# A change to a kernel

A Trainium2 kernel in raw Bass. Each change is traced through the code before it is run; then its result is given, and at the end why.

## The inputs

From the reference program:

~~~python
kernel_name = 'mk_cond_seq_d2_seqx_r4_5f8fd4'
~~~

The reference program's inputs, by name, type and shape:

~~~text
x: float32 [128, 64, 256]
cond_1024: float32 [128, 256]
mask_BxS_bk1: bool [128, 64]
L0_cond_qkv_w: float32 [768, 256]
L0_cond_qkv_b: float32 [768]
L0_cond_proj_w: float32 [256, 256]
L0_cond_proj_b: float32 [256]
L0_cond_fc1_w: float32 [1024, 256]
L0_cond_fc1_b: float32 [1024]
L0_cond_fc2_w: float32 [256, 1024]
L0_cond_fc2_b: float32 [256]
L0_cond_ada_w: float32 [1536, 256]
L0_cond_ada_b: float32 [1536]
L1_cond_W_ada: float32 [256, 256]
L1_cond_b_ada: float32 [256]
L1_cond_ln1_g: float32 [256]
L1_cond_ln1_b: float32 [256]
L1_cond_Wqkv: float32 [3072, 256]
L1_cond_qn_g: float32 [64]
L1_cond_qn_b: float32 [64]
L1_cond_kn_g: float32 [64]
L1_cond_kn_b: float32 [64]
L1_cond_Wout: float32 [256, 1024]
L1_cond_mlp_g: float32 [256]
L1_cond_mlp_b: float32 [256]
L1_cond_Wgate: float32 [8, 256]
L1_cond_fc1s: float32 [8, 1024, 256]
L1_cond_b1s: float32 [8, 1024]
L1_cond_fc2s: float32 [8, 256, 1024]
L1_cond_b2s: float32 [8, 256]
~~~

## The kernel

This version passes the check below. Parts that the changes do not touch are left out, as marked.

~~~python
import numpy as np
import concourse.bass as bass
from concourse import mybir
from contextlib import ExitStack
F32 = mybir.dt.float32
BF16 = mybir.dt.bfloat16
I32 = mybir.dt.int32
U32 = mybir.dt.uint32
U8 = mybir.dt.uint8
F32R = mybir.dt.float32r
ALU = mybir.AluOpType
ACT = mybir.ActivationFunctionType
AX = mybir.AxisListType.X
P = 128
B, S, D = 128, 64, 256
TOK = B * S
NT = TOK // P
DC = D // P
H = 16
# ... lines 20 to 90 left out
    last = n - before - (n - before - first) % by
# ... lines 92 to 98 left out
def later(t):
    return not isinstance(t, int) or t > 0
# ... lines 101 to 103 left out
    return tensor.matmul(to, w_hi, x_hi, start=False, stop=stop)
def split_sum(tensor, to, w_hi, w_lo, x_hi, x_lo, start, stop):
    tensor.matmul(to, w_lo, x_hi, start=start, stop=False, skip_group_check=True)
    tensor.matmul(to, w_hi, x_lo, start=False, stop=False, skip_group_check=True)
    return tensor.matmul(to, w_hi, x_hi, start=False, stop=stop, skip_group_check=True)
class Mem:
    def __init__(self, nc, ctx):
        self.nc, self.ctx, self.sems = nc, ctx, []
    def sb(self, name, shape, dt=F32):
        return self.ctx.enter_context(self.nc.sbuf_tensor(name, shape, dt))
    def ps(self, name, cols):
        return self.ctx.enter_context(self.nc.psum_tensor(name, [P, cols], F32))
    def sem(self, name):
        self.sems.append(self.nc.alloc_semaphore(name))
        return self.sems[-1]
    def clear(self):
        self.nc.all_engine_barrier()
        self.nc.clear_and_free_semaphores(self.sems)
        self.nc.all_engine_barrier()
def attention0_phase(nc, a, g):
    with ExitStack() as ctx:
        m = Mem(nc, ctx)
        VB = 4
        T2 = 2 * P
        HV = HD0 + 1
        xhat = [m.sb(f"a0_xhat{q}", [P, D]) for q in range(2)]
        st = m.sb("a0_st", [P, 6])
        veps = m.sb("a0_veps", [P, 1])
        mv = [m.sb(f"a0_mv{q}", [P, 2]) for q in range(2)]
        rstd = [m.sb(f"a0_rstd{q}", [P, 1]) for q in range(2)]
        hT = m.sb("a0_hT", [P, DC, T2])
        h_hi, h_lo = (m.sb("a0_h_" + n, [P, 2, DC, T2], F32R) for n in ("hi", "lo"))
        qT = m.sb("a0_qT", [P, 2, DC, T2])
        kT = m.sb("a0_kT", [P, 2, DC, T2])
        kbd = m.sb("a0_kbd", [P, DC, 4, P])
        late = m.sb("a0_late", [P, 4 * D * VB])
        pr = m.sb("a0_p", [P, VB, H, S])
        mx = m.sb("a0_mx", [P, H])
        rs = m.sb("a0_rs", [P, H])
        PT = late[:, 0:H * P].rearrange("p (n j q) -> p n j q", n=2, j=H // 2)
        o_sb = m.sb("a0_o", [P, D])
        o_hi, o_lo = (m.sb("a0_o_" + n, [P, DC, P], F32R) for n in ("hi", "lo"))
        wp_hi, wp_lo = (m.sb("a0_wp_" + n, [P, DC, D], F32R) for n in ("hi", "lo"))
        gt = m.sb("a0_gate", [P, D])
        tmps = m.sb("a0_tmp", [P, 2 * D])
        tmp, tmp1 = tmps[:, 0:D], tmps[:, D:2 * D]
        w1, w2 = late[:, H * P:].rearrange("p (c m) -> p c m", c=DC), g.w_stage
        vbB = o_sb[:, :].rearrange("p (c q) -> p c q", c=DC)
        pbB = m.sb("a0_pbB", [P, D])
# ... lines 153 to 159 stand in the diff
        adab = m.sb("a0_adab", [P, 4 * DC])
        bada1, ln1b, shb = (m.sb("a0_" + n, [P, DC]) for n in ("bada1", "ln1b", "shb"))
        parts = [(g.sh_a, 0, 0), (g.sc_a, 1, 0), (g.sh_m, 3, 1), (g.sc_m, 4, 1)]
        jobs = [(tab, k, c, n) for n, (tab, k, _) in enumerate(parts) for c in range(DC)]
        jobs += [(g.sh_1, None, c, 4) for c in range(DC)]
        FIRST = 2 * DC
        b_q, b_k, b_vx = (m.ps("a0_b" + n, 4 * P) for n in ("q", "k", "vx"))
# ... lines 167 to 174 stand in the diff
                 "w_in w_hi w_lo own_hi own_lo vb vb_mm pb").split()
        s = {n: m.sem("a0_" + n) for n in names}
        ident = g.cst[:, C_ID:C_ID + P]
        wqkv_hi, wqkv_lo = g.own_hi, g.own_lo
        FEW = 4
        with nc.Block() as block:
            @block.sync
            def _(sp):
                AHEAD = 14
                def load_x(t):
                    if not isinstance(t, int) or t > 2 * FEW:
                        sp.wait_ge(s["x_in"], 16 * (t - 2 * FEW))
                    sp.dma_start(g.X[:, t, :], a["x"][t]).then_inc(s["x_in"], 16)
                def load_gates(t):
                    if later(t):
                        sp.wait_ge(s["p2"], t)
                    for b in range(2):
                        sp.dma_start(gt[b * S:(b + 1) * S, :],
                                     g.gate_dram[bass.ds(2 * t + b, 1), 0:D].to_broadcast([S, D]))\
                            .then_inc(s["gate"], 16)
                sp.dma_start(cT, a["condT"]).then_inc(s["in_c"], 16)
                sp.dma_start(wada[:, :, 0:2 * D], a["ada_w"][:, :, 0:2 * D]).then_inc(s["in_wada"], 16)
                sp.dma_start(adab[:, :], a["ada_b"]).then_inc(s["in_b"], 16)
                sp.dma_start(g.X[:, 0:FEW, :], a["x"][0:FEW].rearrange("t p d -> p t d")).then_inc(s["in_x0"], 16)
                sp.dma_start(g.wqkv0, a["qkv0_w"]).then_inc(s["in_wqkv"], 16)
                sp.dma_start(g.cst, a["consts"]).then_inc(s["in_consts"], 16)
                sp.dma_start(g.wproj0, a["proj0_w"]).then_inc(s["in_wproj"], 16)
                sp.dma_start(g.qkb0, a["qk0_b"]).then_inc(s["in_qk"], 16)
                sp.dma_start(mask_rows[:, :], a["maskT"]).then_inc(s["in_mask"], 16)
                for b in range(2):
                    sp.dma_start(mask_keys[b * S:(b + 1) * S, :, :],
                                 a["mask"][b:b + 1].to_broadcast([S, NT, S])).then_inc(s["in_mask"], 16)
                sp.dma_start(g.X[:, FEW:2 * FEW, :], a["x"][FEW:2 * FEW].rearrange("t p d -> p t d"))\
                    .then_inc(s["in_x1"], 16)
                sp.dma_start(wada[:, :, 2 * D:], a["ada_w"][:, :, 2 * D:]).then_inc(s["in_wada_rest"], 16)
                sp.dma_start(wada1, a["ada1_w"]).then_inc(s["in_wada_rest"], 16)
                sp.dma_start(bada1[:, :], a["ada1_b"]).then_inc(s["in_b1"], 16)
                sp.dma_start(ln1b[:, :], a["ln1_b"]).then_inc(s["in_b1"], 16)
                for j, k in enumerate((2, 5)):
                    sp.dma_start(gbias[:, j * D:(j + 1) * D],
                                 a["ada_row"][:, k * D:(k + 1) * D].to_broadcast([P, D])).then_inc(s["in_b1"], 16)
                sp.dma_start(g.vb0, a["v0_b"]).then_inc(s["in_vb"], 16)
                sp.dma_start(g.pb0, a["proj0_row"].to_broadcast([P, D])).then_inc(s["in_vb"], 16)
# ... lines 218 to 224 stand in the diff
                sp.dma_start(w1[:, :, :], a["fc1_0_w"]).then_inc(s["w_in"], 16)
                sp.wait_ge(s["own_lo"], 2)
                sp.wait_ge(s["vb_mm"], 1)
                sp.dma_start(w2[:, :, :], a["fc2_0_w"]).then_inc(s["w_in"], 16)
                with sp.Fori(1, NT - AHEAD + 1) as t:
                    load_x(t + AHEAD - 1)
                    load_gates(t)
                with sp.Fori(NT - AHEAD + 1, NT) as t:
                    load_gates(t)
                sp.wait_ge(s["in_ln1g"], 16)
            @block.scalar
            def _(act):
                def step(i, has, turn):
                    def turned_out(n):
                        act.wait_ge(s["pT"], 2 * (i - 4) + n + 1)
                        nc.scalar.copy(PT[:, turn % 2, 4 * n:4 * n + 4, :].rearrange("p j q -> p (j q)"),
                                       b_pt[:, :]).then_inc(s["pT_out"], 1)
                    if has(-4):
                        if has(-6):
                            act.wait_ge(s["o"], i - 5)
                        turned_out(0)
                    if has(-6):
                        act.wait_ge(s["oT"], i - 5)
                        nc.scalar.copy(o_hi[:, :, :], b_pj[:, D:2 * D].rearrange("p (c q) -> p c q", c=DC))\
                            .then_inc(s["o_hi"], 1)
                    if has(-1):
                        act.wait_ge(s["v"], i)
                        if isinstance(i, int) and i == 1:
                            act.wait_ge(s["cleared"], 4)
                        if has(-5):
                            act.wait_ge(s["o"], i - 4)
                        for r in range(2):
                            for b in range(2):
                                last = nc.scalar.copy(
                                    g.vm[r * S:(r + 1) * S, (turn - 1) % VB, b, :, r * HV:r * HV + HD0],
                                    b_vx[b * S:(b + 1) * S, r * P:(r + 1) * P].rearrange("p (j d) -> p j d", d=HD0))
                        last.then_inc(s["vm"], 1)
                    if has(-3):
                        act.wait_ge(s["shifted"], i - 2)
                        pa = pr[:, (turn - 3) % VB, :, :]
                        nc.scalar.activation(pa, pa, ACT.Exp, scale=SCALE0).then_inc(s["exped"], 1)
                    if has(3):
                        act.wait_ge(s["xT"], i + 4)
                        if has(1):
                            act.wait_ge(s["h_lo"], i + 2)
                        for c in range(DC):
                            for b in range(2):
                                col = bass.ds(2 * (i + 3) + b, 1)
                                at = (turn + 3) % 2 * P + b * S
# ... lines 274 to 280 left out
                    if has(-6):
                        act.wait_ge(s["proj"], i - 5)
                        if isinstance(i, int) and i == 6:
# ... lines 284 to 286 left out
                        nc.scalar.copy(tmp[:, :], b_pj[:, 0:D]).then_inc(s["proj_out"], 1)
                    if has(0) and turn % 2 == 0:
# ... lines 289 to 291 left out
                        for c in range(DC):
                            last = nc.scalar.activation(kT[:, turn // 2 % 2, c, :], b_k[:, c * T2:(c + 1) * T2],
                                                        ACT.Identity, bias=g.qkb0[:, DC + c:DC + c + 1])
                        last.then_inc(s["k_out"], 2)
                    if has(0) and turn % 2 == 1:
# ... lines 297 to 299 left out
                        for c in range(DC):
                            last = nc.scalar.activation(qT[:, turn // 2 % 2, c, :], b_q[:, c * T2:(c + 1) * T2],
                                                        ACT.Identity, bias=g.qkb0[:, c:c + 1])
                        last.then_inc(s["q_out"], 2)
                    if isinstance(i, int) and i == -1:
# ... lines 305 to 307 left out
                    if isinstance(i, int) and i == NT + 2:
                        act.wait_ge(s["w_in"], 32)
                        nc.scalar.copy(g.w1_hi, w1[:, :, :]).then_inc(s["w_hi"], 1)
                    if isinstance(i, int) and i == NT + 3:
                        nc.scalar.copy(g.w2_hi, w2[:, :, :]).then_inc(s["w_hi"], 1)
                act.wait_ge(s["in_c"], 16)
                nc.scalar.activation(sT, cT, ACT.Silu).then_inc(s["silu"], 1)
                act.wait_ge(s["in_wqkv"], 16)
                nc.scalar.copy(wqkv_hi, g.wqkv0).then_inc(s["own_hi"], 1)
                act.wait_ge(s["table_out"], FIRST)
# ... lines 318 to 320 left out
            def _(pool):
                def step(i, has, turn):
                    if has(-7):
# ... lines 324 to 326 left out
                        if isinstance(i, int) and i == 7:
                            pool.wait_ge(s["pb"], 1)
                        nc.gpsimd.tensor_tensor(tmp1[:, :], tmp[:, :], pbB[:, :], ALU.add).then_inc(s["p1"], 1)
                        pool.wait_ge(s["p1"], i - 6)
                        pool.wait_ge(s["gate"], 32 * (i - 6))
                        nc.gpsimd.tensor_tensor(tmp1[:, :], tmp1[:, :], gt[:, :], ALU.mult).then_inc(s["p2"], 1)
                        pool.wait_ge(s["p2"], i - 6)
                        nc.gpsimd.tensor_tensor(g.X[:, i - 7, :], g.X[:, i - 7, :], tmp1[:, :], ALU.add)\
                            .then_inc(s["res"], 1)
                    if has(2):
                        at = slice(turn % 2 * P, (turn % 2 + 1) * P)
                        pair = (turn + 2) // 2 % 2
                        pool.wait_ge(s["h_hi"], i + 3)
                        nc.gpsimd.tensor_tensor(h_lo[:, pair, :, at], hT[:, :, at], h_hi[:, pair, :, at].bitcast(F32),
                                                ALU.subtract).then_inc(s["h_lo"], 1)
                    if has(5):
                        pool.wait_ge(s["eps"], i + 6)
                        if has(3):
                            pool.wait_ge(s["xhat"], i + 4)
                        q = (turn + 5) % 2
                        nc.gpsimd.tensor_tensor(rstd[q][:, :], veps[:, :], g.mhalf[:, 0:1], ALU.pow)\
                            .then_inc(s["rstd"], 1)
                    if has(-1):
                        pool.wait_ge(s["k_out"], i)
                        if isinstance(i, int) and i == 1:
                            pool.wait_ge(s["in_consts"], 16)
                            pool.wait_ge(s["hidden"], 8)
                        if has(-2):
                            pool.wait_ge(s["s"], i - 1)
                        toks = slice((turn - 1) % 2 * P, ((turn - 1) % 2 + 1) * P)
                        for c in range(DC):
                            last = nc.gpsimd.tensor_tensor(
                                kbd[:, c, :, :],
                                kT[:, (turn - 1) // 2 % 2, c, toks].unsqueeze(1).to_broadcast([P, 4, P]),
                                g.cst[:, C_QUAD:C_QUAD + 4].unsqueeze(2).to_broadcast([P, 4, P]), ALU.mult)
                        last.then_inc(s["kbd"], 1)
                    if isinstance(i, int) and i == 1:
                        pool.wait_ge(s["own_hi"], 2)
                        nc.gpsimd.tensor_tensor(wp_lo[:, :, :], g.wproj0, wp_hi[:, :, :].bitcast(F32), ALU.subtract)\
                            .then_inc(s["own_lo"], 1)
                nc.gpsimd.memset(g.mhalf[:, :], -0.5).then_inc(s["cleared"], 1)
                nc.gpsimd.memset(g.vm[:, :, :, :, :], 0.0).then_inc(s["cleared"], 1)
                for r in range(2):
                    pool.wait_ge(s["cleared"], r + 2)
                    at = r * HV + HD0
                    nc.gpsimd.memset(g.vm[r * S:(r + 1) * S, :, :, :, at:at + 1], 1.0).then_inc(s["cleared"], 1)
                pool.wait_ge(s["cleared"], 4)
                pipeline_by(VB, pool, step, NT, 5, 7)
            @block.vector
            def _(dve):
# ... lines 377 to 390 stand in the diff
                def step(i, has, turn):
                    pa = pr[:, (turn - 2) % VB, :, :]
                    if has(-6):
                        dve.wait_ge(s["o_hi"], i - 5)
                        nc.vector.tensor_tensor(o_lo[:, :, :], b_pj[:, D:2 * D].rearrange("p (c q) -> p c q", c=DC),
                                                o_hi[:, :, :].bitcast(F32), ALU.subtract).then_inc(s["o_lo"], 1)
                    if has(-5):
                        dve.wait_ge(s["o"], i - 4)
                        heads = b_o[:, 0:H * HV].rearrange("p (h d) -> p h d", d=HV)
                        nc.vector.reciprocal(rs[:, :], heads[:, :, HD0]).then_inc(s["recip"], 1)
                        dve.wait_ge(s["recip"], i - 4)
                        if has(-6):
                            dve.wait_ge(s["oT"], i - 5)
                        nc.vector.tensor_tensor(o_sb[:, :].rearrange("p (h d) -> p h d", h=H), heads[:, :, 0:HD0],
                                                rs[:, :].unsqueeze(2).to_broadcast([P, H, HD0]), ALU.mult)\
                            .then_inc(s["normed"], 1)
                    if has(2):
                        at = slice(turn % 2 * P, (turn % 2 + 1) * P)
                        dve.wait_ge(s["hT"], i + 3)
                        if turn % 2 == 0 and has(-1):
                            dve.wait_ge(s["v"], i)
                        nc.vector.reduce_max(h_hi[:, (turn + 2) // 2 % 2, :, at], hT[:, :, at].unsqueeze(3), AX)\
                            .then_inc(s["h_hi"], 1)
                    if has(4):
                        dve.wait_ge(s["rstd"], i + 5)
                        if has(2):
                            dve.wait_ge(s["xT"], i + 3)
                        q = turn % 2
                        nc.vector.tensor_scalar(xhat[q][:, :], g.X[:, i + 4, :], mv[q][:, 0:1], rstd[q][:, 0:1],
                                                ALU.subtract, ALU.mult).then_inc(s["xhat"], 1)
                    if has(5):
                        if isinstance(i, int) and i + 5 < 2 * FEW:
                            dve.wait_ge(s["in_x0" if i + 5 < FEW else "in_x1"], 16)
                        else:
                            dve.wait_ge(s["x_in"], 16 * (i + 6 - 2 * FEW))
                        nc.vector.bn_stats(st[:, :], g.X[:, i + 5, :]).then_inc(s["stats"], 1)
                        if has(3):
                            dve.wait_ge(s["xhat"], i + 4)
                        dve.wait_ge(s["stats"], i + 6)
                        dve.sem_inc(s["dve_held"], 1)
                        nc.vector.bn_aggr(mv[(turn + 5) % 2][:, :], st[:, :]).then_inc(s["aggr"], 1)
                        dve.wait_ge(s["aggr"], i + 6)
                        if has(4):
# ... lines 434 to 439 stand in the diff
                        nc.vector.scalar_tensor_tensor(
                            scores, scores, g.mrow[:, bass.ds(i - 2, 1)],
                            g.hidden[:, i - 2, :].unsqueeze(1).to_broadcast([P, H, S]),
                            ALU.mult, ALU.add).then_inc(s["scored"], 1)
                        dve.wait_ge(s["scored"], i - 1)
                        nc.vector.reduce_max(mx[:, :], scores, AX).then_inc(s["maxed"], 1)
                        dve.wait_ge(s["maxed"], i - 1)
                        if has(-6):
                            dve.wait_ge(s["pT"], 2 * (i - 5))
                        nc.vector.tensor_tensor(pa, scores, mx[:, :].unsqueeze(2).to_broadcast([P, H, S]),
                                                ALU.subtract).then_inc(s["shifted"], 1)
                    if isinstance(i, int) and i == -4:
                        tables(0, FIRST)
                    if isinstance(i, int) and i == -3:
                        dve.wait_ge(s["own_hi"], 1)
                        nc.vector.tensor_tensor(wqkv_lo, g.wqkv0, wqkv_hi.bitcast(F32), ALU.subtract)\
                            .then_inc(s["own_lo"], 1)
                    if isinstance(i, int) and i == -2:
                        dve.wait_ge(s["in_mask"], 48)
                        nc.vector.tensor_scalar(g.mrow, mask_rows[:, :], 1.0, None, ALU.mult).then_inc(s["hide"], 1)
                        nc.vector.tensor_scalar(hide[:, :], mask_rows[:, :], -HIDE, None, ALU.mult)\
                            .then_inc(s["hide"], 1)
                        dve.wait_ge(s["hide"], 2)
                    if isinstance(i, int) and -1 <= i < 1:
                        for n in range(4 * (i + 1), 4 * (i + 2)):
                            part = slice(n * (NT // 8), (n + 1) * (NT // 8))
                            nc.vector.scalar_tensor_tensor(
# ... lines 467 to 487 stand in the diff
                        dve.wait_ge(s["w_hi"], 1)
                        nc.vector.tensor_tensor(g.w1_lo, w1[:, :, :], g.w1_hi.bitcast(F32), ALU.subtract)\
                            .then_inc(s["w_lo"], 1)
                pipeline_by(VB, dve, step, NT, 5, 6)
                dve.wait_ge(s["w_hi"], 2)
                nc.vector.tensor_tensor(g.w2_lo, w2[:, :, :], g.w2_hi.bitcast(F32), ALU.subtract)\
                    .then_inc(s["w_lo"], 1)
                dve.wait_ge(s["w_lo"], 2)
            @block.tensor
            def _(pe):
# ... lines 498 to 509 stand in the diff
                    pair = turn // 2 % 2
                    def turn_probs(n):
                        for k in range(4):
                            j = 4 * n + k
                            last = nc.tensor.transpose(
                                b_pt[:, k * P:(k + 1) * P],
                                pr[:, turn % VB, 2 * j:2 * j + 2, :].rearrange("p h k -> p (h k)"), ident)
                        last.then_inc(s["pT"], 1)
                    def product(to, off, done):
                        for n in range(DC):
                            cols = slice((off + n) * P, (off + n + 1) * P)
                            for kc in range(DC):
                                last = split_sum(nc.tensor, to[:, n * T2:(n + 1) * T2], wqkv_hi[:, kc, cols],
                                                 wqkv_lo[:, kc, cols], h_hi[:, pair, kc, :], h_lo[:, pair, kc, :],
                                                 n == 0 and kc == 0, kc == DC - 1)
                        last.then_inc(s[done], 2)
                    if has(-4):
                        pe.wait_ge(s["exped"], i - 3)
                        if has(-5):
                            pe.wait_ge(s["pT_out"], 2 * (i - 4))
                        turn_probs(0)
                    if has(-6):
                        pe.wait_ge(s["normed"], i - 5)
                        if has(-7):
                            pe.wait_ge(s["proj_out"], i - 6)
                        elif isinstance(i, int) and i == 6:
                            pe.wait_ge(s["pb"], 1)
                            pe.wait_ge(s["own_lo"], 2)
                        for c in range(DC):
                            last = nc.tensor.transpose(b_pj[:, D + c * P:D + (c + 1) * P],
                                                       o_sb[:, c * P:(c + 1) * P], ident)
                        last.then_inc(s["oT"], 1)
                    if has(-5):
# ... lines 543 to 548 stand in the diff
                                last = nc.tensor.matmul(b_o[toks, 2 * j * HV:2 * (j + 1) * HV],
                                                        PT[:, (turn - 5) % 2, j, toks],
                                                        g.vm[:, (turn - 5) % VB, b, j, :], start=True, stop=True)
                        last.then_inc(s["o"], 1)
                    if has(-4):
                        pe.wait_ge(s["pT_out"], 2 * (i - 4) + 1)
                        turn_probs(1)
                    if has(0) and turn % 2 == 0:
                        pe.wait_ge(s["h_lo"], i + 2)
                        if isinstance(i, int) and i == 0:
                            pe.wait_ge(s["own_lo"], 1)
                            pe.wait_ge(s["table_out"], FIRST)
                        if has(-2):
                            pe.wait_ge(s["k_out"], i)
                        product(b_k, DC, "k")
                    if has(0) and turn % 2 == 1:
                        if has(-2):
                            pe.wait_ge(s["q_out"], i - 1)
                        product(b_q, 0, "q")
                    if has(3):
                        pe.wait_ge(s["xhat"], i + 4)
                        if has(-1):
                            pe.wait_ge(s["vm"], i)
                        elif later(i + 3):
                            pe.wait_ge(s["hT"], i + 3)
                        for c in range(DC):
                            last = nc.tensor.transpose(b_vx[:, D + c * P:D + (c + 1) * P],
                                                       xhat[(turn + 3) % 2][:, c * P:(c + 1) * P], ident)
                        last.then_inc(s["xT"], 1)
# ... lines 578 to 585 stand in the diff
                        for c in range(DC):
                            for r in range(2):
                                feats = slice(r * S, (r + 1) * S)
                                for b in range(2):
                                    at = turn % 2 * P + b * S
                                    toks = slice(b * S, (b + 1) * S)
                                    last = nc.tensor.matmul(b_s[toks, r * 512 + c * 256:r * 512 + (c + 1) * 256],
                                                            qT[feats, (turn - 2) // 2 % 2, c, at:at + S],
                                                            kbd[feats, c, :, toks], start=True, stop=True)
                        last.then_inc(s["s"], 1)
                    if has(-6):
                        pe.wait_ge(s["o_lo"], i - 5)
                        for kc in range(DC):
                            last = split_product(nc.tensor, b_pj[:, 0:D], o_hi[:, kc, :], o_lo[:, kc, :],
                                                 wp_hi[:, kc, :], wp_lo[:, kc, :], kc == 0, kc == DC - 1)
                        last.then_inc(s["proj"], 1)
                    if has(0):
                        if has(3):
                            pe.wait_ge(s["hT"], i + 4)
                        elif has(-1):
                            pe.wait_ge(s["vm"], i)
                        toks = slice(turn % 2 * P, (turn % 2 + 1) * P)
                        for kc in range(DC):
                            last = split_product(nc.tensor, b_vx[:, 0:D], h_hi[:, pair, kc, toks], h_lo[:, pair, kc, toks],
# ... lines 610 to 626 stand in the diff
                        last.then_inc(s["vb_mm"], 1)
                pe.wait_ge(s["silu"], 1)
                pe.wait_ge(s["in_wada"], 16)
                tables(0, FIRST)
                pe.wait_ge(s["in_consts"], 16)
                pipeline_by(VB, pe, step, NT, 3, 6)
        m.clear()
def mlp0_phase(nc, a, g):
    with ExitStack() as ctx:
        m = Mem(nc, ctx)
        b1 = m.sb("m0_b1", [P, MC])
        b2 = m.sb("m0_b2", [P, D])
        xhat = m.sb("m0_xhat", [P, GT, D])
        st = m.sb("m0_st", [P, GT, 6])
        mv = m.sb("m0_mv", [P, GT, 2])
        veps = m.sb("m0_veps", [P, GT])
        rstd = m.sb("m0_rstd", [P, GT])
        hT = m.sb("m0_hT", [P, DC, GTOK])
        h_hi, h_lo = (m.sb("m0_h_" + n, [P, 2, DC, GTOK], F32R) for n in ("hi", "lo"))
        RING = 4
        LAG = 2
        uf = m.sb("m0_u", [P, RING, GTOK])
        u_hi, u_lo = (m.sb("m0_u_" + n, [P, RING, GTOK], F32R) for n in ("hi", "lo"))
        gt = m.sb("m0_gate", [P, GT, D])
        tmp = m.sb("m0_tmp", [P, 2, D])
        tmp2 = m.sb("m0_tmp2", [P, 2, D])
        wst = m.sb("wst", [P, DC, WQK])
        wsum = m.sb("wsum", [P, DC, WQK // HD1])
        wmean = m.sb("wmean", [P, DC, WQK // HD1])
        b_u = [m.ps(f"m0_bu{j}", GTOK) for j in range(2)]
        b_x = [m.ps(f"m0_bx{j}", GTOK) for j in range(DC)]
        b_y = [[m.ps(f"m0_by{p}{q}", 2 * D) for q in range(2)] for p in range(2)]
        names = ("b1 b2 gate stats aggr eps rstd xhat xT hT h_hi h_lo u gelu u_hi u_lo y p1 p2 res held "
                 "wst wsum wmean wcen wsplit").split()
        s = {n: m.sem("m0_" + n) for n in names}
        ident = g.cst[:, C_ID:C_ID + P]
        with nc.Block() as block:
            @block.sync
            def _(sp):
                sp.dma_start(b1[:, :], a["fc1_0_b"]).then_inc(s["b1"], 16)
                sp.dma_start(b2[:, :], a["fc2_0_row"].to_broadcast([P, D])).then_inc(s["b2"], 16)
                def load_gates(i):
                    if later(i):
                        sp.wait_ge(s["p2"], 2 * i)
                    for b in range(2):
                        rows = g.gate_dram[bass.ds(2 * GT * i, 2 * GT), D:2 * D]\
                            .rearrange("(t b) d -> b t d", b=2)
                        sp.dma_start(gt[b * S:(b + 1) * S, :, :], rows[b:b + 1].to_broadcast([S, GT, D]))\
                            .then_inc(s["gate"], 16)
# ... lines 676 to 732 left out
            def _(dve):
                def moments(i):
# ... lines 735 to 743 left out
                    nc.vector.tensor_scalar(veps[:, :], mv[:, :, 1], EPS0, None, ALU.add).then_inc(s["eps"], 1)
# ... lines 745 to 776 left out
                def add(i, p, q):
# ... lines 778 to 784 left out
                    nc.vector.tensor_tensor(tmp[:, :, :], b_y[p][q][:, :].rearrange("p (k d) -> p k d", k=2),
                                            b2[:, :].unsqueeze(1).to_broadcast([P, 2, D]), ALU.add)\
# ... lines 787 to 791 left out
                    nc.vector.tensor_tensor(g.X[:, tiles, :], g.X[:, tiles, :], tmp2[:, :, :], ALU.add)\
# ... lines 793 to 798 left out
                def step(i, has, turn):
                    for n in range(MC):
# ... lines 801 to 804 left out
                        if has(-1) and n in (2, 3):
                            add(i - 1, (turn - 1) % 2, n - 2)
# ... lines 807 to 863 left out
def attention1_phase(nc, a, out, g):
    with ExitStack() as ctx:
# ... lines 866 to 878 left out
        qT, kT = m.sb("a1_qT", [P, H // 2, P]), m.sb("a1_kT", [P, H // 2, P])
# ... lines 880 to 902 left out
        with nc.Block() as block:
# ... lines 904 to 915 left out
            def _(act):
                def step(i, has, turn):
# ... lines 918 to 964 left out
                    if has(0):
                        act.wait_ge(s["qkT"], i + 1)
                        nc.scalar.activation(qT[:, :, :].rearrange("p j t -> p (j t)"), b_qk[:, 0:V1], ACT.Identity,
# ... lines 968 to 993 left out
            def _(dve):
                def step(i, has):
# ... lines 996 to 1009 left out
                    def moments(n):
                        dve.wait_ge(s["red"], QG * i + n + 1)
                        nc.vector.tensor_scalar(vq[:, 8 * n:8 * n + 8], ss[:, 8 * n:8 * n + 8], 1.0 / HD1, EPS1,
                                                ALU.mult, ALU.add).then_inc(s["vq"], 1)
                    if has(0):
                        dve.wait_ge(s["xT"], i + 1)
                        for c in range(DC):
                            last = nc.vector.scalar_tensor_tensor(
# ... lines 1018 to 1021 left out
                                ALU.mult, ALU.add)
# ... lines 1023 to 1045 left out
                    if has(-2):
# ... lines 1047 to 1050 left out
                        nc.vector.tensor_tensor(xs[:, :], g.X[:, i - 2, :], b_b[0][:, 0:D], ALU.add)\
                            .then_inc(s["res"], 1)
                    if has(1):
                        dve.wait_ge(s["aggr"], i + 2)
                        nc.vector.tensor_scalar(veps[:, :], mv[:, 1:2], EPS1, None, ALU.add).then_inc(s["eps"], 1)
# ... lines 1056 to 1100 left out
            def _(pe):
                def step(i, has, turn):
                    def scores():
# ... lines 1104 to 1109 left out
                        for j in range(H // 2):
                            for r in range(2):
                                feats = slice(r * HD1, (r + 1) * HD1)
                                for b in range(2):
                                    toks = slice(b * S, (b + 1) * S)
                                    last = nc.tensor.matmul(b_a[toks, r * BK + j * S:r * BK + (j + 1) * S],
                                                            qT[feats, j, toks], kT[feats, j, toks],
# ... lines 1117 to 1125 left out
                    def turn_qk(first, end):
                        for n in range(first, end):
# ... lines 1128 to 1130 left out
                        if end == QG:
# ... lines 1132 to 1224 left out
def route_phase(nc, a, g):
    with ExitStack() as ctx:
# ... lines 1227 to 1263 left out
        names = ("max sub exp sum recip prob prob_t saved tr part key low_part count count_a counted digit base cand "
                 "masks scan pre off place turned slots ints lo hi hot_hi hot_lo tables pair pair_p lists tiles rows_out held "
# ... lines 1266 to 1278 left out
        with whole, nc.Block() as block:
# ... lines 1280 to 1290 left out
            def _(act):
                def table_part(kind, q):
# ... lines 1293 to 1298 left out
                    nc.scalar.activation(to, src.to_broadcast([P, NT // 2 // PARTS, R, 2]), ACT.Copy,
                                         scale=float(R) if kind == 1 else 1.0).then_inc(s["tables"], 1)
# ... lines 1301 to 1346 left out
            def _(dve):
# ... lines 1348 to 1364 left out
                for i in range(2 * STAGE):
# ... lines 1366 to 1371 left out
                    for c in range(2):
                        nc.vector.tensor_scalar(junk[:, c, :], x[:, :], now[:, c:c + 1], None,
                                                ALU.is_ge, ALU.add, accum_out=cnt[:, c:c + 1])\
# ... lines 1375 to 1377 left out
                    else:
                        nc.vector.scalar_tensor_tensor(base[:, :], cst[:, C_SIGN:C_SIGN + RADIX], now[:, 4:5],
                                                       row_of(i + 1), ALU.mult, ALU.add).then_inc(s["base"], 1)
# ... lines 1381 to 1393 left out
                    nc.vector.scalar_tensor_tensor(cand[:, :], step_of(i), dig[:, 0:1], base[:, :],
                                                   ALU.mult, ALU.add).then_inc(s["cand"], 1)
                    if i == STAGE - 1:
                        dve.wait_ge(s["cand"], STAGE)
                        dve.wait_ge(s["low_part"], 1)
                        nc.vector.scalar_tensor_tensor(key[:, :], hif[:, :], cand[:, 4:5], lof[:, :],
                                                       ALU.subtract, ALU.add).then_inc(s["key"], 1)
# ... lines 1401 to 1405 left out
                nc.vector.tensor_tensor_scan(inc_g[:, :], ones[:, :], gt[:, :], 0.0, ALU.mult, ALU.add)\
# ... lines 1407 to 1409 left out
                nc.vector.tensor_tensor_scan(inc_e[:, :], ones[:, :], eq[:, :], 0.0, ALU.mult, ALU.add)\
# ... lines 1411 to 1415 left out
                nc.vector.scalar_tensor_tensor(sg[:, :], inc_g[:, :], off[:, 0:1], gt[:, :], ALU.add, ALU.mult)\
# ... lines 1417 to 1421 left out
                nc.vector.scalar_tensor_tensor(se[:, :], inc_e[:, :], off[:, 1:2], eq[:, :], ALU.add, ALU.mult)\
                    .then_inc(s["place"], 1)
                dve.wait_ge(s["place"], 2)
                nc.vector.tensor_tensor(place[:, :], sg[:, :], se[:, :], ALU.add).then_inc(s["place"], 1)
                seen = b_t[:, :].rearrange("p (b e m) -> p b e m", b=4, e=E)
                dve.wait_ge(s["turned"], 1)
                nc.vector.tensor_scalar(slot[:, :, :].rearrange("p e (m b) -> p b e m", b=4), seen, -1.0, None, ALU.add)\
# ... lines 1429 to 1439 left out
                dve.wait_ge(s["tables"], 3 * PARTS)
# ... lines 1441 to 1443 left out
                for e in range(E + 2):
# ... lines 1445 to 1457 left out
                    if 1 <= e <= E:
                        j = e - 1
                        dve.wait_ge(s["tiles"], e)
                        for q in range(4):
                            cols = slice(SH * q, SH * (q + 1))
                            nc.vector.tensor_tensor(g.rows[R * q:R * (q + 1), j, :], tiles[:, cols],
                                                    b_l[j % 2][0:R, R + SH * q:R + SH * (q + 1)], ALU.add)\
# ... lines 1465 to 1504 left out
def experts_phase(nc, a, out, g):
    with ExitStack() as ctx:
# ... lines 1507 to 1536 left out
        with nc.Block() as block:
# ... lines 1538 to 1587 left out
            def _(pool):
                rows_of = g.tok_dram.rearrange("t p d -> (t p) d")
                out_rows = out.rearrange("t p d -> (t p) d")
                for i in range(-1, NI + 1):
# ... lines 1592 to 1615 left out
                    if 1 <= i:
# ... lines 1617 to 1621 left out
                        for k in range(GT):
# ... lines 1623 to 1626 left out
                            nc.gpsimd.indirect_dma_start(
                                out_rows, bass.IndirectOffsetOnAxis(g.rows[:, e, c:c + 1], 0),
                                ys[h][:, k, :], None, compute_op=ALU.add).then_inc(s[f"added{h}"], 16)
# ... lines 1630 to 1632 left out
            def _(dve):
# ... lines 1634 to 1643 left out
                def moments(i):
# ... lines 1645 to 1661 left out
                    nc.vector.tensor_scalar(veps[:, :], mv[:, :, 1], EPS1, None, ALU.add).then_inc(s["eps"], 1)
# ... lines 1663 to 1677 left out
                def weigh(i, q):
# ... lines 1679 to 1686 left out
                    nc.vector.tensor_tensor(tmp[:, :, :], b_y[i % 2][q][:, :].rearrange("p (k d) -> p k d", k=2),
                                            b2[:, e:e + 1, :].to_broadcast([P, 2, D]), ALU.add).then_inc(s["y1"], 1)
# ... lines 1689 to 1777 left out
def program(nc, a, out, phases=9):
    with ExitStack() as ctx:
# ... lines 1780 to 1783 left out
        g.sh_1 = m.sb("shift_1", [P, DC, B])
# ... lines 1785 to 1790 left out
        g.gate_dram = nc.dram_tensor("gates_of_rows", [B, 2 * D], F32, kind="Internal").ap()
        with ExitStack() as ctx0:
# ... lines 1793 to 1799 left out
            g.sh_m, g.sc_m = (m0.sb(n, [P, DC, B]) for n in ("shift_mlp", "scale_mlp"))
            with ExitStack() as ctx1:
                m1 = Mem(nc, ctx1)
                g.sh_a, g.sc_a = (m1.sb(n, [P, DC, B]) for n in ("shift_msa", "scale_msa"))
# ... lines 1804 to 1883 left out
def kernel(**inputs):
# ... lines 1885 to 1893 left out
    return r.results[0]["out"].reshape(B, S, D)
~~~

## The check

Each version is built for the chip and then run in the instruction-level simulator with its race detector on. The run must end, and the outputs must be finite and agree with the reference within bounds. A version can fail by a data race, a semaphore race, a deadlock, NaN or inf, wrong values, a read of memory that it has not written, or a refusal by the build. The simulator fills memory that was never written with NaN and refuses most reads of bytes that still belong to an earlier tile.

## Change 1, to the kernel above

~~~diff
--- before.py
+++ after.py
@@ -153,7 +153,7 @@
         wada = late[:, 0:DC * 6 * D].rearrange("p (c m) -> p c m", c=DC)
         wada1 = late[:, DC * 6 * D:DC * 7 * D].rearrange("p (c m) -> p c m", c=DC)
         gbias, gates = late[:, DC * 7 * D:DC * 8 * D], tmps
-        cT, sT = (qT[:, n, :, 0:B] for n in range(2))
+        cT, sT = qT[:, 0, :, 0:B], o_sb[:, :].rearrange("p (c b) -> p c b", c=DC)
         mask_keys = kbd[:, :, :, :].rearrange("p c j q -> p (c j q)").bitcast(U8).rearrange("p (t k) -> p t k", t=NT)
         mask_rows = m.sb("a0_mask_rows", [P, NT], U8)
         hide = m.sb("a0_hide", [P, NT])
@@ -167,8 +167,8 @@
         b_s = m.ps("a0_bs", H * S)
         b_pt = m.ps("a0_bpt", 4 * P)
         b_o, b_pj = m.ps("a0_bo", 4 * P), m.ps("a0_bpj", 2 * D)
-        banks = [b_pt, b_o, b_q, b_k]
-        table_bank = [banks[n] if n < FIRST else banks[n % 2] for n in range(len(jobs))]
+        table_at = [bank[:, 0:P] for bank in (b_pt, b_o, b_q, b_k)]
+        table_at += [b_pt[:, n * P:(n + 1) * P] for n in range(4)] + [b_pj[:, n * P:(n + 1) * P] for n in range(2)]
         names = ("in_c in_wada in_wada_rest in_b in_b1 in_x0 in_x1 in_wqkv in_wproj in_vb in_qk in_consts in_mask in_ln1g "
                  "silu table_mm table_out gate_mm gate_out gate_saved cleared hide hidden shb x_in stats aggr eps rstd xhat xT hT h_hi h_lo q k v q_out k_out kbd vm s scored maxed "
                  "shifted exped recip pT pT_out o normed oT o_hi o_lo proj proj_out p1 p2 res gate pe_held dve_held "
@@ -218,7 +218,7 @@
                 sp.dma_start(g.ln1g, a["ln1_g"]).then_inc(s["in_ln1g"], 16)
                 for t in range(2 * FEW, AHEAD):
                     load_x(t)
-                sp.wait_ge(s["gate_out"], 2)
+                sp.wait_ge(s["gate_out"], 1)
                 sp.dma_start(g.gate_dram, gates[:, :]).then_inc(s["gate_saved"], 16)
                 sp.wait_ge(s["gate_saved"], 16)
                 load_gates(0)
@@ -377,14 +377,14 @@
                 def tables(first, end):
                     for n in range(first, end):
                         tab, k, c, q = jobs[n]
-                        dve.wait_ge(s["table_mm"], n + 1)
+                        dve.wait_ge(s["table_mm"], n + 1 if n < FIRST else end)
                         if n == 0:
                             dve.wait_ge(s["in_b"], 16)
                         if k is None:
-                            last = nc.vector.tensor_scalar(tab[:, c, :], table_bank[n][:, 0:P], shb[:, c:c + 1], None,
+                            last = nc.vector.tensor_scalar(tab[:, c, :], table_at[n], shb[:, c:c + 1], None,
                                                            ALU.add)
                         else:
-                            last = nc.vector.tensor_scalar(tab[:, c, :], table_bank[n][:, 0:P],
+                            last = nc.vector.tensor_scalar(tab[:, c, :], table_at[n],
                                                            adab[:, 2 * q + c:2 * q + c + 1], float(q % 2),
                                                            ALU.add, ALU.add)
                         last.then_inc(s["table_out"], 1)
@@ -434,6 +434,15 @@
                             dve.wait_ge(s["rstd"], i + 5)
                         nc.vector.tensor_scalar(veps[:, :], mv[(turn + 5) % 2][:, 1:2], EPS0, None, ALU.add)\
                             .then_inc(s["eps"], 1)
+                    if isinstance(i, int) and i == 2:
+                        dve.wait_ge(s["in_b1"], 64)
+                        nc.vector.tensor_tensor(shb[:, :], bada1[:, :], ln1b[:, :], ALU.add).then_inc(s["shb"], 1)
+                        tables(FIRST, 2 * FIRST)
+                    if isinstance(i, int) and i == 3:
+                        dve.wait_ge(s["shb"], 1)
+                        tables(2 * FIRST, len(jobs))
+                        dve.wait_ge(s["gate_mm"], 1)
+                        nc.vector.tensor_tensor(gates[:, :], b_o[:, :], gbias, ALU.add).then_inc(s["gate_out"], 1)
                     if has(-2):
                         dve.wait_ge(s["s"], i - 1)
                         scores = b_s[:, :].rearrange("p (h k) -> p h k", h=H)
@@ -467,21 +476,12 @@
                                 g.hidden[:, part, :], mask_keys[:, part, :], -1.0,
                                 hide[:, part].unsqueeze(2).to_broadcast([P, NT // 8, S]), ALU.add, ALU.mult)\
                                 .then_inc(s["hidden"], 1)
-                    if isinstance(i, int) and i == 0:
-                        dve.wait_ge(s["in_b1"], 64)
-                        nc.vector.tensor_tensor(shb[:, :], bada1[:, :], ln1b[:, :], ALU.add).then_inc(s["shb"], 1)
-                        dve.wait_ge(s["shb"], 1)
-                        tables(FIRST, len(jobs))
-                        for j in range(2):
-                            dve.wait_ge(s["gate_mm"], j + 1)
-                            nc.vector.tensor_tensor(gates[:, j * D:(j + 1) * D], b_s[:, 512 * j:512 * j + D],
-                                                    gbias[:, j * D:(j + 1) * D], ALU.add).then_inc(s["gate_out"], 1)
                     if isinstance(i, int) and i == 3:
                         dve.wait_ge(s["in_vb"], 32)
                         for c in range(DC):
                             last = nc.vector.tensor_copy(vbB[:, c, :], g.vb0[:, c:c + 1].to_broadcast([P, P]))
                         last.then_inc(s["vb"], 1)
-                    if isinstance(i, int) and i == 4:
+                    if isinstance(i, int) and i == 5:
                         dve.wait_ge(s["vb_mm"], 1)
                         nc.vector.tensor_tensor(pbB[:, :], b_pj[:, 0:D], g.pb0, ALU.add).then_inc(s["pb"], 1)
                     if isinstance(i, int) and i == NT + 3:
@@ -498,12 +498,12 @@
                 def tables(first, end):
                     for n in range(first, end):
                         tab, k, c, _ = jobs[n]
-                        if n >= FIRST:
-                            pe.wait_ge(s["table_out"], max(FIRST, n - 1))
+                        if n == FIRST:
+                            pe.wait_ge(s["table_out"], FIRST)
                         for kc in range(DC):
                             w = wada1[:, kc, c * P:(c + 1) * P] if k is None else \
                                 wada[:, kc, k * D + c * P:k * D + (c + 1) * P]
-                            last = nc.tensor.matmul(table_bank[n][:, 0:P], w, sT[:, kc, :],
+                            last = nc.tensor.matmul(table_at[n], w, sT[:, kc, :],
                                                     start=(kc == 0), stop=(kc == DC - 1))
                         last.then_inc(s["table_mm"], 1)
                 def step(i, has, turn):
@@ -543,6 +543,8 @@
                         if has(-6):
                             pe.wait_ge(s["normed"], i - 5)
                         pe.wait_ge(s["pT_out"], 2 * (i - 4))
+                        if isinstance(i, int) and i == 5:
+                            pe.wait_ge(s["gate_out"], 1)
                         for j in range(H // 2):
                             for b in range(2):
                                 toks = slice(b * S, (b + 1) * S)
@@ -578,8 +580,6 @@
                     if has(-2):
                         pe.wait_ge(s["kbd"], i - 1)
                         pe.wait_ge(s["q_out"], i - 1)
-                        if isinstance(i, int) and i == 2:
-                            pe.wait_ge(s["gate_out"], 2)
                         if has(-3):
                             pe.wait_ge(s["shifted"], i - 2)
                         pe.sem_inc(s["pe_held"], 1)
@@ -610,17 +610,20 @@
                                                  wqkv_hi[:, kc, 2 * D:3 * D], wqkv_lo[:, kc, 2 * D:3 * D],
                                                  kc == 0, kc == DC - 1)
                         last.then_inc(s["v"], 1)
-                    if isinstance(i, int) and i == 0:
+                    if isinstance(i, int) and i == 1:
                         pe.wait_ge(s["in_wada_rest"], 32)
-                        tables(FIRST, len(jobs))
+                        tables(FIRST, 2 * FIRST)
+                    if isinstance(i, int) and i == 2:
+                        tables(2 * FIRST, len(jobs))
                         for j, k in enumerate((2, 5)):
                             for kc in range(DC):
-                                last = nc.tensor.matmul(b_s[:, 512 * j:512 * j + D], sT[:, kc, :],
+                                last = nc.tensor.matmul(b_o[:, j * D:(j + 1) * D], sT[:, kc, :],
                                                         wada[:, kc, k * D:(k + 1) * D],
                                                         start=(kc == 0), stop=(kc == DC - 1))
-                            last.then_inc(s["gate_mm"], 1)
-                    if isinstance(i, int) and i == 3:
+                        last.then_inc(s["gate_mm"], 1)
+                    if isinstance(i, int) and i == 4:
                         pe.wait_ge(s["vb"], 1)
+                        pe.wait_ge(s["table_out"], len(jobs))
                         for kc in range(DC):
                             last = nc.tensor.matmul(b_pj[:, 0:D], vbB[:, kc, :], g.wproj0[:, kc, :],
                                                     start=(kc == 0), stop=(kc == DC - 1))
~~~

### Trace

1. Hunks in order.
- `sT` moves from `qT[:, 1, :, 0:B]` to a view of `o_sb`; `cT` stays in `qT[:, 0]`.
- `table_bank` becomes `table_at`: jobs 0-3 in b_pt, b_o, b_q, b_k; jobs 4-7 in four 128-column slices of b_pt; jobs 8-9 in `b_pj[:, 0:256]`.
- SP waits for `gate_out` 1 instead of 2.
- DVE `tables` waits for `end` when n >= FIRST, and reads `table_at[n]`.
- DVE gains blocks at i==2 (shb, jobs 4-7) and i==3 (jobs 8-9, one gates add out of b_o); the i==0 block goes; `pb` moves from i==4 to i==5.
- PE `tables` waits once, at n == FIRST.
- PE step 5 waits for `gate_out` 1 before b_o; the step 2 wait before b_s goes.
- PE jobs 4-7 run at the end of step 1; jobs 8-9 and the gates (into b_o, one `gate_mm`) at the end of step 2; the vb product moves to step 4, with a wait for `table_out` = len(jobs).

2. Shapes. `jobs` holds 4*2 + 2 = 10 entries and `table_at` 4 + 4 + 2 = 10. `o_sb` is [128, 256], so "p (c b)" with c=2 gives b=128=B, matching `cT`. b_o has 512 fp32 columns, one 2 KiB bank; gates at j=0 fill 0:256 and at j=1 256:512. `gates` = `tmps`, 512 wide; `gbias` = `late[:, 3584:4096]`, 512 wide. The wide add has one PSUM input and one SBUF input, which VectorE may take. `adab[:, 2*q+c]` reaches column 7 of 8. All operands fit.

3. Who uses the bytes of `o_sb`? ACT writes sT by Silu and increments `silu`; PE waits for `silu` 1 before any table. Last sT readers: the gate matmuls at the end of PE step 2. The next writer is the vbB copy at DVE i==3, which stands after the new i==3 block with `dve.wait_ge(s["gate_mm"], 1)`. That increment rides the very last gate matmul, and matmuls complete in program order, so every sT read is over.

4. vbB is then read by PE at the end of step 4, where formerly it was step 3. The next write of `o_sb` is the normalising multiply in DVE step 5, and the `vb_mm` wait now stands later in that step. Is the write unguarded? DVE first takes `dve.wait_ge(s["o"], i - 4)` = 1. `o` reaches 1 only by PE step 5's last product, issued after the step 4 vb matmuls; in-order completion on PE covers it.

5. b_pt. PE at step 1 waits for `table_out` 4, so DVE's read of job 0 is done. Jobs 4-7 are written as consecutive closed groups (kc=0 start, kc=1 stop). A start clears the bank's bits, not the data, and no group is open across another's start, so finished slices survive. DVE waits for `table_mm` 8 before job 4's read, so no read overlaps job 5's write in the same bank. That explains `end`.

6. The next writer of b_pt is `turn_probs(0)` in PE step 4. Its wait is `exped` 1, from ACT step 3, which waits for `shifted` 1, from DVE step 2. In DVE step 2 the table reads stand before the has(-2) block, which ends in the `shifted` instruction; the VectorE queue is strict FIFO and instructions on both sides are separated by waits on `scored` and `maxed`. The reads precede PE's write.

7. b_o. Job 1 was read before `table_out` 4, so the gate writes at step 2 are clear. DVE reads the bank after `gate_mm` 1, which is the end of both j. PE next writes b_o at step 5, after `gate_out` 1. Nothing in PE steps 3 and 4 names b_o.

8. b_pj. Jobs 8-9 are the first writes. DVE reads them after `table_mm` 10. PE's vb product at step 4 waits for `table_out` 10, which both reads have incremented. `pb` is read at the end of DVE step 5 after `vb_mm`; PE step 5 does not write b_pj; step 6 has `pe.wait_ge(s["pb"], 1)` before its transposes into the same bank. Closed for bank conflicts as well.

9. b_s: the removed step 2 wait guarded gate data in b_s. The gates no longer go there, so its first user is the scores product. No reader is left behind.

10. `late`. PT covers 0:2048 and overlaps wada. ACT writes PT at step 4 after `pT` 1, issued by PE after step 2's wada reads. w1 covers 2048:4096 (wada, wada1, gbias). SP loads it after `gate_saved` 16, hence after the gates add, hence after `gate_mm`. Both orders hold. w2's load still waits for `own_lo` 2 and `vb_mm` 1.

11. `qT[:, 0]`: ACT read cT by Silu, and its step 1 copy stands behind `act.wait_ge(s["table_out"], FIRST)`, which needs PE's tables and so PE's wait for `silu` 1. `in_b1` 64 counts four DMAs of 16 (bada1, ln1b, two gbias), a full total, so no partial count can pass.

12. Deadlock, by hand.
- DVE step 2 waits for PE's end of step 1. PE step 1 needs xhat 5 (DVE step 0), hT 5 (ACT step 1, which needs h_lo 3 from DVE step 0's h_hi) and the wada DMAs, which wait for nothing. No DVE step 2 is involved.
- DVE step 3 waits for PE's end of step 2. That needs xhat 6 (DVE step 1), kbd 1 (Pool step 1, hidden 8 from DVE steps -1 and 0), q_out 1, vm 2, and hT 6 (ACT step 2, h_lo 4, DVE step 1). Clear of DVE step 3.
- PE step 3 needs shifted 1 (DVE step 2) and xhat 7 (DVE step 2). DVE step 3 later waits for `s` 2, from PE step 3.
- PE step 4 waits for vb and `table_out` 10, both DVE step 3. DVE step 5 waits for `o` 1 and `s` 4, both PE step 5, and `vb_mm`, PE step 4. PE step 6's `pb` comes from DVE step 5.
- SP holds at `vb_mm` before loading tile 14; tiles 0-13 are already in flight, and DVE needs tile 14 only at i=9.

13. Is i==5 a Python integer on DVE, so that `pb` is emitted? The body of `pipeline_by` is left out. But has(-6) is false at 5 and true in the steady loop, so step 5 must be peeled; the same goes for PE's i==5.

14. Are there other users of `gate_out` or `gate_mm`? Printed ones agree with counts of 1. ACT's i==6 lines, 284-286, are left out; they guard tmp in some way not shown. ACT's waits before the q copy are left out too, but sT no longer lies there.

15. Weighing: no order is missing in the printed lines, and each table and gate value is the same sum as before. The riskiest new access is DVE step 5's write of `o_sb` over vbB, closed by the `s["o"]` wait together with PE's in-order completion; next is `turn_probs(0)` into b_pt, closed by the `exped` chain. The forecast is a pass, with the residual risk in unseen waits.

Verdict before the run: it passes the check (chance of passing: 88 in 100).

### Result

The version passed the check. It also gave the right result on a Trainium2 chip.

## Why change 1 passed

A near version failed with a data race:

~~~text
PsumBankConflict: PSUM bank conflict (core 0): DVE READ(a0_bpt) and the earlier PE WRITE(a0_bpt) both use PSUM bank 5, partitions 0-31, and nothing orders them: the earlier instruction is PE instruction #62 and engine DVE is only synchronized with PE instructions through #56.
Prior Instruction I-2036 :  PE Matmult out=[dt.float32@a0_bpt_set+384:[[512, 128], [1, 128]]] in=[dt.float32@a0_o_set+128:[[256, 128], [1, 128]], dt.float32@a0_late_set+2688:[[4096, 128], [1, 128]]] start_tensor_calc=False stop_tensor_calc=True tile_size=(128, 128) tile_position=(0, 0)  update:S[a0_table_mm]++1
[cut]
~~~

From that version to this one:

~~~diff
--- before.py
+++ after.py
@@ -378,5 +378,5 @@
                     for n in range(first, end):
                         tab, k, c, q = jobs[n]
-                        dve.wait_ge(s["table_mm"], n + 1)
+                        dve.wait_ge(s["table_mm"], n + 1 if n < FIRST else end)
                         if n == 0:
                             dve.wait_ge(s["in_b"], 16)
~~~

The easiest place to break is the new packing of jobs 4 to 7 into one PSUM bank: `table_at += [b_pt[:, n * P:(n + 1) * P] for n in range(4)]`. PE waits only once, at `if n == FIRST`, and then writes all four slices with no wait between them. DVE must therefore not read the first slice until the last is written. That is kept by `dve.wait_ge(s["table_mm"], n + 1 if n < FIRST else end)`, which with `end` = 8 holds job 4's read until all four increments of this batch have come. With `end` = 10 it does the same for jobs 8 and 9 in b_pj.

The near version had `n + 1`. Its message reports a DVE read of a0_bpt against PE #62, which writes a0_bpt at offset 384, the slice of job 7, while DVE is synchronized only through #56. At two matmuls per job, #56 is likely job 4's last and #62 job 7's last, so the read is likely job 4's, allowed at `table_mm` 5.

The columns are disjoint. The PSUM page of the Trainium skill gives the rule: two engines collide by bank and 32-partition quadrant, not by address. The message names bank 5, partitions 0-31. Jobs 0 to 3 keep `n + 1` safely because each has its own bank.

The trace in hindsight. The forecast was right. Step 5 decided it: it tied the `end` wait to PE's later writes in the same bank, the fault that the near version shows. The wait counts of step 12 recount correctly, for instance `xhat` 5 from DVE step 0 and `hT` 6 from ACT step 2.

Step 13 inferred the peeled steps without the body of `pipeline_by`, and step 14 left ACT's waits at i==6 and before the q copy open. The pass shows that these did no harm in the simulated run. The chip's right result is separate evidence that this version works there. The near version on a chip is not run.

To carry over. When matmul results that had banks of their own are packed as slices into one PSUM bank and the producer's per-slice waits are dropped, check that the first read by another engine waits for the last write to that bank, not just for its own slice.
